# A change to a kernel

A Trainium2 kernel in Tile for eight cores. Each change is traced through the code before it is run; then its result is given, and at the end why.

## The inputs

From the reference program:

~~~python
kernel_name = 'mk_sandwich_d1_jaxref_r4_6f7050'
~~~

The reference program's inputs, by name, type and shape, before any split over the cores:

~~~text
L0_attn_x: bfloat16 [2, 2048, 256]
L0_attn_w_qkv: bfloat16 [256, 768]
L0_attn_w_proj: bfloat16 [256, 256]
L0_attn_q_gamma: bfloat16 [16]
L0_attn_q_beta: bfloat16 [16]
L0_attn_k_gamma: bfloat16 [16]
L0_attn_k_beta: bfloat16 [16]
L0_ffn_router_w: bfloat16 [8, 256]
L0_ffn_experts_bias: bfloat16 [8]
L0_ffn_w1: bfloat16 [8, 256, 512]
L0_ffn_w3: bfloat16 [8, 256, 512]
L0_ffn_w2: bfloat16 [8, 512, 256]
L0_ffn_sw1: bfloat16 [1, 256, 512]
L0_ffn_sw3: bfloat16 [1, 256, 512]
L0_ffn_sw2: bfloat16 [1, 512, 256]
~~~

## The kernel

This version passes the check below.

~~~python
import concourse.bass as bass
import concourse.tile as tile
from concourse import mybir
from concourse.masks import make_identity
F32 = mybir.dt.float32
BF = mybir.dt.bfloat16
U32 = mybir.dt.uint32
ALU = mybir.AluOpType
ACTF = mybir.ActivationFunctionType
AX = mybir.AxisListType
EPS = 1e-5
P = 128
NB = 4
NT = 16
H = 16
D = 16
C = 256
E = 9
HID = 512
def input_shard_spec():
    return {"L0_attn_x": ("core_a", None, None)}
def kernel(tc, ins, outs):
    nc = tc.nc
    out = outs[0]
    x = ins["L0_attn_x"]
    V, S, G, PE, SY = nc.vector, nc.scalar, nc.gpsimd, nc.tensor, nc.sync
    from contextlib import ExitStack
    with ExitStack() as ctx:
        const = ctx.enter_context(tc.sbuf_pool(name="const", bufs=1))
        work = ctx.enter_context(tc.sbuf_pool(name="work", bufs=2))
        small = ctx.enter_context(tc.sbuf_pool(name="small", bufs=4))
        ptp = ctx.enter_context(tc.sbuf_pool(name="ptp", bufs=4))
        pss = ctx.enter_context(tc.psum_pool(name="pss", bufs=2))
        psa = ctx.enter_context(tc.psum_pool(name="psa", bufs=1))
        psm = ctx.enter_context(tc.psum_pool(name="psm", bufs=3))
        pid = SY.partition_id()
        wqkv = const.tile([P, 2, 768], BF, name="wqkv")
        S.dma_start(out=wqkv[:], in_=ins["L0_attn_w_qkv"][:, :].rearrange("(c p) n -> p c n", p=P))
        xt = []
        for j in range(4):
            t = const.tile([P, 4, C], BF, name=f"x{j}")
            off = ((pid + j) % 4) * 512
            SY.dma_start(out=t[:], in_=x[0, bass.ds(off, 512), :].rearrange("(p n) d -> p n d", n=4))
            xt.append(t)
        gq = const.tile([P, D], BF, name="gq")
        bq = const.tile([P, D], BF, name="bq")
        gk = const.tile([P, D], BF, name="gk")
        S.dma_start(out=gq[:], in_=ins["L0_attn_q_gamma"][:].partition_broadcast(P))
        S.dma_start(out=bq[:], in_=ins["L0_attn_q_beta"][:].partition_broadcast(P))
        S.dma_start(out=gk[:], in_=ins["L0_attn_k_gamma"][:].partition_broadcast(P))
        ebias = const.tile([P, 8], BF, name="ebias")
        S.dma_start(out=ebias[:], in_=ins["L0_ffn_experts_bias"][:].partition_broadcast(P))
        rw = const.tile([8, C], BF, name="rw")
        S.dma_start(out=rw[:], in_=ins["L0_ffn_router_w"][:, :])
        wp = const.tile([P, 2, C], BF, name="wp")
        S.dma_start(out=wp[:], in_=ins["L0_attn_w_proj"][:, :].rearrange("(c p) n -> p c n", p=P))
        ident = const.tile([P, P], BF, name="ident")
        make_identity(nc, ident[:])
        cen = const.tile([P, 2, P], BF, name="cen")
        V.memset(cen[:], -1.0 / C)
        V.tensor_tensor(cen[:, 0, :], cen[:, 0, :], ident[:], ALU.add)
        nhalf = const.tile([P, 1], F32, name="nhalf")
        G.memset(nhalf[:], -0.5)
        iota8 = const.tile([P, 8], F32, name="iota8")
        G.iota(iota8[:], [[1, 8]], base=0, channel_multiplier=0, allow_small_or_imprecise_dtypes=True)
        tiny = const.tile([P, 1], F32, name="tiny")
        G.memset(tiny[:], 1e-12)
        KT = const.tile([P, 4, 2048], BF, name="KT")
        QT = const.tile([P, 4, 512], BF, name="QT")
        VA = const.tile([P, NT, H, D + 1], BF, name="VA")
        G.memset(VA[:, :, :, D], 1.0)
        kaug = [const.tile([P, H, 32], BF, name=f"kaug{i}") for i in range(2)]
        qaug = [const.tile([P, H, 32], BF, name=f"qaug{i}") for i in range(2)]
        for i in range(2):
            V.memset(kaug[i][:].bitcast(U32), 0)
            V.memset(kaug[i][:, :, D], 1.0)
            V.memset(qaug[i][:].bitcast(U32), 0)
        wc = const.tile([P, 2, 768], BF, name="wc")
        for co in range(2):
            for (lo, n) in ((0, 512), (512, 256)):
                pw = psm.tile([P, 512], F32, name="m")
                for ci in range(2):
                    PE.matmul(pw[:, :n], lhsT=cen[:, 0 if ci == co else 1, :], rhs=wqkv[:, ci, lo:lo + n],
                              start=ci == 0, stop=ci == 1)
                if lo == 0:
                    mw = small.tile([P, 32], F32, name="mw")
                    V.tensor_reduce(mw[:], pw[:].rearrange("p (h d) -> p h d", d=D), AX.X, ALU.add)
                    mw2 = small.tile([P, 32], F32, name="mw2")
                    V.tensor_scalar(mw2[:], mw[:], 1.0 / D, None, ALU.mult)
                    V.tensor_tensor(wc[:, co, :512].rearrange("p (h d) -> p h d", d=D),
                                    pw[:].rearrange("p (h d) -> p h d", d=D),
                                    mw2[:].unsqueeze(2).broadcast_to([P, 32, D]), ALU.subtract)
                else:
                    S.copy(wc[:, co, 512:], pw[:, :256])
        qa = const.tile([P, D], F32, name="qa")
        qb = const.tile([P, D], F32, name="qb")
        V.scalar_tensor_tensor(qa[:], gq[:], 0.25, gk[:], ALU.mult, ALU.mult)
        V.scalar_tensor_tensor(qb[:], bq[:], 0.25, gk[:], ALU.mult, ALU.mult)
        rwT = const.tile([P, 2, 8], BF, name="rwT")
        prw = psm.tile([P, 2, 8], BF, name="m")
        for c in range(2):
            PE.transpose(prw[:, c, :], rw[:, c * P:(c + 1) * P], ident[:8, :8])
        V.tensor_copy(rwT[:], prw[:])
        def rstd_act(dst, src):
            l = small.tile(list(src.shape), F32, name="lnv")
            S.activation(l[:], src, ACTF.Ln)
            S.activation(dst, l[:], ACTF.Exp, scale=-0.5)
        def keys(tb):
            j, n = tb // 4, tb % 4
            xs = xt[j][:, n, :]
            st = small.tile([P, 6], F32, name="st")
            V.bn_stats(st[:], xs)
            mv = small.tile([P, 2], F32, name="mv")
            V.bn_aggr(mv[:], st[:])
            ex = small.tile([P, 1], F32, name="ex")
            V.tensor_scalar(ex[:], mv[:, 1:2], EPS, EPS, ALU.add, ALU.mult)
            px = psm.tile([P, 2, P], BF, name="m")
            for c in range(2):
                PE.transpose(px[:, c, :], xs[:, c * P:(c + 1) * P], ident[:])
            xT = work.tile([P, 2, P], BF, name="xT")
            V.tensor_copy(xT[:], px[:])
            pk = psm.tile([P, 512], F32, name="m")
            for c in range(2):
                PE.matmul(pk[:], lhsT=xT[:, c, :], rhs=wc[:, c, 256:768], start=c == 0, stop=c == 1)
            sq = work.tile([P, C], F32, name="sq")
            S.activation(sq[:], pk[:, :C], ACTF.Square)
            own = tb < NB
            vr = small.tile([P, H + 1], F32, name="vr")
            ss = small.tile([P, H], F32, name="ss")
            V.tensor_reduce(ss[:], sq[:].rearrange("p (h d) -> p h d", d=D), AX.X, ALU.add)
            V.tensor_scalar(vr[:, :H], ss[:], 1.0 / D, ex[:], ALU.mult, ALU.add)
            V.tensor_scalar(vr[:, H:], mv[:, 1:2], EPS, None, ALU.add)
            rs = small.tile([P, H + 1], F32, name="rs")
            rstd_act(rs[:], vr[:])
            ka = kaug[tb % 2]
            V.tensor_tensor(ka[:, :, :D], pk[:, :C].rearrange("p (h d) -> p h d", d=D),
                            rs[:, :H].unsqueeze(2).broadcast_to([P, H, D]), ALU.mult)
            V.tensor_scalar(VA[:, tb, :, :D], pk[:, C:].rearrange("p (h d) -> p h d", d=D), rs[:, H:], None, ALU.mult)
            pt = psm.tile([P, 4, P], BF, name="m")
            for g in range(4):
                PE.transpose(pt[:, g, :], ka[:, 4 * g:4 * g + 4, :].rearrange("p h d -> p (h d)"), ident[:])
            V.tensor_copy(KT[:, :, tb * P:(tb + 1) * P], pt[:])
            if own:
                pq = psm.tile([P, 512], F32, name="m")
                for c in range(2):
                    PE.matmul(pq[:, :C], lhsT=xT[:, c, :], rhs=wc[:, c, :256], start=c == 0, stop=c == 1)
                sq = work.tile([P, C], F32, name="sq")
                S.activation(sq[:], pq[:, :C], ACTF.Square)
                ss = small.tile([P, H], F32, name="ss")
                V.tensor_reduce(ss[:], sq[:].rearrange("p (h d) -> p h d", d=D), AX.X, ALU.add)
                vq = small.tile([P, H], F32, name="vq")
                V.tensor_scalar(vq[:], ss[:], 1.0 / D, ex[:], ALU.mult, ALU.add)
                rq = small.tile([P, H], F32, name="rq")
                rstd_act(rq[:], vq[:])
                q1 = work.tile([P, H, D], F32, name="q1")
                V.tensor_tensor(q1[:], pq[:, :C].rearrange("p (h d) -> p h d", d=D),
                                rq[:].unsqueeze(2).broadcast_to([P, H, D]), ALU.mult)
                G.tensor_tensor(q1[:], q1[:], qa[:].unsqueeze(1).broadcast_to([P, H, D]), ALU.mult)
                G.tensor_tensor(q1[:], q1[:], qb[:].unsqueeze(1).broadcast_to([P, H, D]), ALU.add)
                qt = qaug[tb % 2]
                V.tensor_copy(qt[:, :, :D], q1[:])
                q2 = work.tile([P, H, D], F32, name="q2")
                S.activation(q2[:], q1[:], ACTF.Square)
                n2 = small.tile([P, H], F32, name="n2")
                V.tensor_reduce(n2[:], q2[:], AX.X, ALU.add)
                ln2 = small.tile([P, H], F32, name="ln2")
                S.activation(ln2[:], n2[:], ACTF.Ln, scale=16.0, bias=tiny[:])
                mb = small.tile([P, H], F32, name="mb")
                S.activation(mb[:], ln2[:], ACTF.Exp, scale=0.5)
                V.tensor_scalar(qt[:, :, D], mb[:], -1.0, None, ALU.mult)
                pt = psm.tile([P, 4, P], BF, name="m")
                for g in range(4):
                    PE.transpose(pt[:, g, :], qt[:, 4 * g:4 * g + 4, :].rearrange("p h d -> p (h d)"), ident[:])
                V.tensor_copy(QT[:, :, tb * P:(tb + 1) * P], pt[:])
        w1 = const.tile([P, E, 2, HID], BF, name="w1")
        w3 = const.tile([P, E, 2, HID], BF, name="w3")
        w2 = const.tile([P, E, 4, C], BF, name="w2")
        def load_expert(e):
            if e == 8:
                a, b, c = ins["L0_ffn_sw1"][0, :, :], ins["L0_ffn_sw3"][0, :, :], ins["L0_ffn_sw2"][0, :, :]
            else:
                a, b, c = ins["L0_ffn_w1"][e, :, :], ins["L0_ffn_w3"][e, :, :], ins["L0_ffn_w2"][e, :, :]
            SY.dma_start(out=w1[:, e], in_=a.rearrange("(c p) h -> p c h", p=P))
            SY.dma_start(out=w3[:, e], in_=b.rearrange("(c p) h -> p c h", p=P))
            SY.dma_start(out=w2[:, e], in_=c.rearrange("(k p) d -> p k d", p=P))
        def attn_tb(n, tb, av):
            for p in range(2):
                s = pss.tile([P, 1024], F32, name="s")
                for g in range(4):
                    for b in range(2):
                        r = 2 * p + b
                        PE.matmul(s[:, b * 512 + g * P:b * 512 + (g + 1) * P],
                                  lhsT=KT[32 * r:32 * r + 32, g, tb * P:(tb + 1) * P],
                                  rhs=QT[32 * r:32 * r + 32, g, n * P:(n + 1) * P], start=True, stop=True)
                pt = ptp.tile([P, 1024], BF, name="pt")
                S.activation(pt[:], s[:], ACTF.Exp)
                for b in range(2):
                    for g in range(4):
                        h = 4 * g + 2 * p + b
                        PE.matmul(av[:, h, :], lhsT=pt[:, b * 512 + g * P:b * 512 + (g + 1) * P],
                                  rhs=VA[:, tb, h, :], start=(tb == 0 and p == 0 and b == 0 and g == 0),
                                  stop=(tb == NT - 1), skip_group_check=True)
        def rstd_pool(dst, var):
            ve = small.tile([P, 1], F32, name="ve")
            G.tensor_scalar(ve[:], var, EPS, None, ALU.add)
            G.tensor_tensor(dst, ve[:], nhalf[:], ALU.pow)
        def ln_stats(src):
            st = small.tile([P, 6], F32, name="lst")
            V.bn_stats(st[:], src)
            mv = small.tile([P, 2], F32, name="lmv")
            V.bn_aggr(mv[:], st[:])
            rs = small.tile([P, 1], F32, name="lrs")
            rstd_pool(rs[:], mv[:, 1:2])
            return mv, rs
        def moe(n, av):
            rec = small.tile([P, H], F32, name="rec")
            V.reciprocal(rec[:], av[:, :, D])
            o = work.tile([P, H, D], BF, name="o")
            V.tensor_tensor(o[:], av[:, :, :D], rec[:].unsqueeze(2).broadcast_to([P, H, D]), ALU.mult)
            po = psm.tile([P, 2, P], BF, name="m")
            for c in range(2):
                PE.transpose(po[:, c, :], o[:, 8 * c:8 * c + 8, :].rearrange("p h d -> p (h d)"), ident[:])
            oT = work.tile([P, 2, P], BF, name="oT")
            V.tensor_copy(oT[:], po[:])
            pp = psm.tile([P, 512], F32, name="m")
            for c in range(2):
                PE.matmul(pp[:, :C], lhsT=oT[:, c, :], rhs=wp[:, c, :], start=c == 0, stop=c == 1)
            mv, rs = ln_stats(pp[:, :C])
            t = work.tile([P, C], F32, name="t")
            V.tensor_scalar(t[:], pp[:, :C], mv[:, 0:1], rs[:], ALU.subtract, ALU.mult)
            x1 = work.tile([P, C], F32, name="x1")
            V.tensor_tensor(x1[:], t[:], xt[0][:, n, :], ALU.add)
            mv, rs = ln_stats(x1[:])
            xn = work.tile([P, C], F32, name="xn")
            V.tensor_scalar(xn[:], x1[:], mv[:, 0:1], rs[:], ALU.subtract, ALU.mult)
            xh = work.tile([P, 2, C], BF, name="xh")
            V.tensor_copy(xh[:, 0, :], xn[:])
            V.tensor_tensor(xh[:, 1, :], xn[:], xh[:, 0, :], ALU.subtract)
            px = psm.tile([P, 4, P], BF, name="m")
            for i in range(2):
                for c in range(2):
                    PE.transpose(px[:, 2 * i + c, :], xh[:, i, c * P:(c + 1) * P], ident[:])
            xT = work.tile([P, 4, P], BF, name="x2T")
            V.tensor_copy(xT[:], px[:])
            yield
            pl = psm.tile([P, 512], F32, name="m")
            for i in range(4):
                PE.matmul(pl[:, :8], lhsT=xT[:, i, :], rhs=rwT[:, i % 2, :], start=i == 0, stop=i == 3)
            lg = small.tile([P, 8], F32, name="lg")
            V.tensor_tensor(lg[:], pl[:, :8], ebias[:], ALU.add)
            mx = small.tile([P, 8], F32, name="mx")
            V.max(mx[:], lg[:])
            ix = small.tile([P, 8], U32, name="ix")
            V.max_index(ix[:], mx[:], lg[:])
            ixf = small.tile([P, 2], F32, name="ixf")
            V.tensor_copy(ixf[:], ix[:, 0:2])
            dl = small.tile([P, 1], F32, name="dl")
            V.tensor_tensor(dl[:], mx[:, 0:1], mx[:, 1:2], ALU.subtract)
            th0 = small.tile([P, 1], F32, name="th0")
            S.activation(th0[:], dl[:], ACTF.Tanh, scale=0.5)
            wa = small.tile([P, 1], F32, name="wa")
            V.tensor_scalar(wa[:], th0[:], 1.0, 0.25, ALU.add, ALU.mult)
            wb = small.tile([P, 1], F32, name="wb")
            V.tensor_scalar(wb[:], wa[:], -1.0, 0.5, ALU.mult, ALU.add)
            cw1 = small.tile([P, 8], F32, name="cw1")
            V.tensor_scalar(cw1[:], iota8[:], ixf[:, 0:1], wa[:], ALU.is_equal, ALU.mult)
            cw2 = small.tile([P, 8], F32, name="cw2")
            V.tensor_scalar(cw2[:], iota8[:], ixf[:, 1:2], wb[:], ALU.is_equal, ALU.mult)
            cw = small.tile([P, 8], F32, name="cw")
            V.tensor_tensor(cw[:], cw1[:], cw2[:], ALU.add)
            yield
            acc = work.tile([P, C], F32, name="acc")
            for ei, e in enumerate([8] + list(range(8))):
                h = work.tile([P, 4, P], BF, name="h")
                for half in range(2):
                    gu = psm.tile([P, 2, 2, P], F32, name="m")
                    for wi, w in enumerate((w1, w3)):
                        for k in range(2):
                            hb = 2 * half + k
                            for c in range(2):
                                PE.matmul(gu[:, wi, k, :], lhsT=w[:, e, c, hb * P:(hb + 1) * P], rhs=xT[:, c, :],
                                          start=c == 0, stop=c == 1)
                    th = work.tile([P, 2, P], F32, name="th")
                    S.activation(th[:], gu[:, 0], ACTF.Tanh, scale=0.5)
                    sg = work.tile([P, 2, P], F32, name="sg")
                    V.scalar_tensor_tensor(sg[:], th[:], 1.0, gu[:, 0], ALU.add, ALU.mult)
                    V.tensor_tensor(h[:, 2 * half:2 * half + 2, :], sg[:], gu[:, 1], ALU.mult)
                    yield
                py = psm.tile([P, 512], F32, name="m")
                for k in range(4):
                    PE.matmul(py[:, :C], lhsT=h[:, k, :], rhs=w2[:, e, k, :], start=k == 0, stop=k == 3)
                if ei == 0:
                    V.tensor_scalar(acc[:], py[:, :C], 0.5, None, ALU.mult)
                else:
                    V.scalar_tensor_tensor(acc[:], py[:, :C], cw[:, e:e + 1], acc[:], ALU.mult, ALU.add)
            mv, rs = ln_stats(acc[:])
            t = work.tile([P, C], F32, name="t")
            V.tensor_scalar(t[:], acc[:], mv[:, 0:1], rs[:], ALU.subtract, ALU.mult)
            mine = work.tile([P, C], BF, name="mine")
            V.tensor_tensor(mine[:], t[:], x1[:], ALU.add)
            every = work.tile([P, 8, C], BF, name="every", bufs=4)
            with tc.collective(replica_groups=[list(range(8))], shared_outs=[every[:]], sems=1) as cc:
                (recv,) = cc.sems
                cc.remote_dma_broadcast_einops(every[:], mine[:], remote_sem=recv, repeat="R p f -> S p R f")
                cc.wait_inc(recv, 16, acquire=[every[:]])
            SY.dma_start(out=out[:, :, :].flatten().rearrange("(r p n d) -> n p r d", r=8, p=P, n=4)[n], in_=every[:])
        prev = None
        for n in range(NB):
            av = psa.tile([P, H, D + 1], F32, name="av")
            for tb in range(NT):
                if n == 0:
                    if tb == 0:
                        keys(0)
                    if tb + 1 < NT:
                        keys(tb + 1)
                    if tb >= 4 and tb - 4 < E:
                        load_expert([8, 0, 1, 2, 3, 4, 5, 6, 7][tb - 4])
                attn_tb(n, tb, av)
                if prev is not None:
                    for _ in range(2 if tb < 6 else 1):
                        next(prev, None)
            if prev is not None:
                for _ in prev:
                    pass
            prev = moe(n, av)
        for _ in prev:
            pass
~~~

## The check

Each version is built for the chip and then run in the instruction-level simulator with its race detector on. The run must end, and the outputs must be finite and agree with the reference within bounds. A version can fail by a data race, a semaphore race, a deadlock, NaN or inf, wrong values, a read of memory that it has not written, or a refusal by the build. The simulator fills memory that was never written with NaN and refuses most reads of bytes that still belong to an earlier tile. Tile gives a tile its slot at its first write; tiles of one tag take their slots in the order in which the code first writes them, while other ready work may be reordered; a deadlock over slots is found when the kernel is built.

## Change 1, to the kernel above

~~~diff
--- before.py
+++ after.py
@@ -2,12 +2,16 @@
 import concourse.tile as tile
 from concourse import mybir
 from concourse.masks import make_identity
+from contextlib import ExitStack
 F32 = mybir.dt.float32
 BF = mybir.dt.bfloat16
+HF = mybir.dt.float16
 U32 = mybir.dt.uint32
+I32 = mybir.dt.int32
 ALU = mybir.AluOpType
 ACTF = mybir.ActivationFunctionType
 AX = mybir.AxisListType
+ET = mybir.EngineType
 EPS = 1e-5
 P = 128
 NB = 4
@@ -17,6 +21,7 @@
 C = 256
 E = 9
 HID = 512
+RSQRT_MAGIC = float(0x5F3759DF)
 def input_shard_spec():
     return {"L0_attn_x": ("core_a", None, None)}
 def kernel(tc, ins, outs):
@@ -24,7 +29,6 @@
     out = outs[0]
     x = ins["L0_attn_x"]
     V, S, G, PE, SY = nc.vector, nc.scalar, nc.gpsimd, nc.tensor, nc.sync
-    from contextlib import ExitStack
     with ExitStack() as ctx:
         const = ctx.enter_context(tc.sbuf_pool(name="const", bufs=1))
         work = ctx.enter_context(tc.sbuf_pool(name="work", bufs=2))
@@ -32,7 +36,8 @@
         ptp = ctx.enter_context(tc.sbuf_pool(name="ptp", bufs=4))
         pss = ctx.enter_context(tc.psum_pool(name="pss", bufs=2))
         psa = ctx.enter_context(tc.psum_pool(name="psa", bufs=1))
-        psm = ctx.enter_context(tc.psum_pool(name="psm", bufs=3))
+        psg = ctx.enter_context(tc.psum_pool(name="psg", bufs=2))
+        psy = ctx.enter_context(tc.psum_pool(name="psy", bufs=1))
         pid = SY.partition_id()
         wqkv = const.tile([P, 2, 768], BF, name="wqkv")
         S.dma_start(out=wqkv[:], in_=ins["L0_attn_w_qkv"][:, :].rearrange("(c p) n -> p c n", p=P))
@@ -48,133 +53,156 @@
         S.dma_start(out=gq[:], in_=ins["L0_attn_q_gamma"][:].partition_broadcast(P))
         S.dma_start(out=bq[:], in_=ins["L0_attn_q_beta"][:].partition_broadcast(P))
         S.dma_start(out=gk[:], in_=ins["L0_attn_k_gamma"][:].partition_broadcast(P))
-        ebias = const.tile([P, 8], BF, name="ebias")
-        S.dma_start(out=ebias[:], in_=ins["L0_ffn_experts_bias"][:].partition_broadcast(P))
-        rw = const.tile([8, C], BF, name="rw")
-        S.dma_start(out=rw[:], in_=ins["L0_ffn_router_w"][:, :])
-        wp = const.tile([P, 2, C], BF, name="wp")
-        S.dma_start(out=wp[:], in_=ins["L0_attn_w_proj"][:, :].rearrange("(c p) n -> p c n", p=P))
         ident = const.tile([P, P], BF, name="ident")
         make_identity(nc, ident[:])
+        identh = const.tile([P, P], HF, name="identh")
+        V.tensor_copy(identh[:], ident[:])
         cen = const.tile([P, 2, P], BF, name="cen")
         V.memset(cen[:], -1.0 / C)
         V.tensor_tensor(cen[:, 0, :], cen[:, 0, :], ident[:], ALU.add)
+        KT = const.tile([P, 4, 2048], HF, name="KT")
+        QT = const.tile([P, 4, 512], HF, name="QT")
+        VA = const.tile([P, NT, H, D + 1], HF, name="VA")
+        kaug = [const.tile([P, H, 32], HF, name=f"kaug{i}") for i in range(2)]
+        qaug = const.tile([P, H, 32], HF, name="qaug")
+        for t in kaug + [qaug]:
+            G.memset(t[:].bitcast(U32), 0)
+        for i in range(2):
+            G.memset(kaug[i][:, :, D], 1.0)
+        G.memset(VA[:, :, :, D], 1.0)
         nhalf = const.tile([P, 1], F32, name="nhalf")
         G.memset(nhalf[:], -0.5)
         iota8 = const.tile([P, 8], F32, name="iota8")
         G.iota(iota8[:], [[1, 8]], base=0, channel_multiplier=0, allow_small_or_imprecise_dtypes=True)
-        tiny = const.tile([P, 1], F32, name="tiny")
-        G.memset(tiny[:], 1e-12)
-        KT = const.tile([P, 4, 2048], BF, name="KT")
-        QT = const.tile([P, 4, 512], BF, name="QT")
-        VA = const.tile([P, NT, H, D + 1], BF, name="VA")
-        G.memset(VA[:, :, :, D], 1.0)
-        kaug = [const.tile([P, H, 32], BF, name=f"kaug{i}") for i in range(2)]
-        qaug = [const.tile([P, H, 32], BF, name=f"qaug{i}") for i in range(2)]
-        for i in range(2):
-            V.memset(kaug[i][:].bitcast(U32), 0)
-            V.memset(kaug[i][:, :, D], 1.0)
-            V.memset(qaug[i][:].bitcast(U32), 0)
-        wc = const.tile([P, 2, 768], BF, name="wc")
+        wc = const.tile([P, 2, 768], HF, name="wc")
         for co in range(2):
             for (lo, n) in ((0, 512), (512, 256)):
-                pw = psm.tile([P, 512], F32, name="m")
+                pw = psg.tile([P, 512], F32, name="gu") if lo == 0 else psy.tile([P, 512], F32, name="y")
                 for ci in range(2):
                     PE.matmul(pw[:, :n], lhsT=cen[:, 0 if ci == co else 1, :], rhs=wqkv[:, ci, lo:lo + n],
                               start=ci == 0, stop=ci == 1)
                 if lo == 0:
+                    pwh = pw[:].rearrange("p (h d) -> p h d", d=D)
                     mw = small.tile([P, 32], F32, name="mw")
-                    V.tensor_reduce(mw[:], pw[:].rearrange("p (h d) -> p h d", d=D), AX.X, ALU.add)
-                    mw2 = small.tile([P, 32], F32, name="mw2")
-                    V.tensor_scalar(mw2[:], mw[:], 1.0 / D, None, ALU.mult)
-                    V.tensor_tensor(wc[:, co, :512].rearrange("p (h d) -> p h d", d=D),
-                                    pw[:].rearrange("p (h d) -> p h d", d=D),
-                                    mw2[:].unsqueeze(2).broadcast_to([P, 32, D]), ALU.subtract)
+                    V.tensor_reduce(mw[:], pwh, AX.X, ALU.add)
+                    V.scalar_tensor_tensor(wc[:, co, :512].rearrange("p (h d) -> p h d", d=D),
+                                           mw[:].unsqueeze(2).broadcast_to([P, 32, D]), -1.0 / D, pwh,
+                                           ALU.mult, ALU.add)
                 else:
                     S.copy(wc[:, co, 512:], pw[:, :256])
         qa = const.tile([P, D], F32, name="qa")
         qb = const.tile([P, D], F32, name="qb")
         V.scalar_tensor_tensor(qa[:], gq[:], 0.25, gk[:], ALU.mult, ALU.mult)
         V.scalar_tensor_tensor(qb[:], bq[:], 0.25, gk[:], ALU.mult, ALU.mult)
-        rwT = const.tile([P, 2, 8], BF, name="rwT")
-        prw = psm.tile([P, 2, 8], BF, name="m")
-        for c in range(2):
-            PE.transpose(prw[:, c, :], rw[:, c * P:(c + 1) * P], ident[:8, :8])
-        V.tensor_copy(rwT[:], prw[:])
-        def rstd_act(dst, src):
-            l = small.tile(list(src.shape), F32, name="lnv")
-            S.activation(l[:], src, ACTF.Ln)
-            S.activation(dst, l[:], ACTF.Exp, scale=-0.5)
-        def keys(tb):
-            j, n = tb // 4, tb % 4
-            xs = xt[j][:, n, :]
-            st = small.tile([P, 6], F32, name="st")
-            V.bn_stats(st[:], xs)
-            mv = small.tile([P, 2], F32, name="mv")
-            V.bn_aggr(mv[:], st[:])
-            ex = small.tile([P, 1], F32, name="ex")
-            V.tensor_scalar(ex[:], mv[:, 1:2], EPS, EPS, ALU.add, ALU.mult)
-            px = psm.tile([P, 2, P], BF, name="m")
+        am = small.tile([P, 1], F32, name="am")
+        V.tensor_reduce(am[:], qa[:], AX.X, ALU.max, apply_absolute_value=True)
+        bm = small.tile([P, 1], F32, name="bm")
+        V.tensor_reduce(bm[:], qb[:], AX.X, ALU.add, apply_absolute_value=True)
+        negm = const.tile([P, 1], F32, name="negm")
+        V.tensor_scalar(am[:], am[:], 4.0, bm[:], ALU.mult, ALU.add)
+        V.tensor_scalar(negm[:], am[:], -4.0, None, ALU.mult)
+        V.tensor_copy(qaug[:, :, D], negm[:].broadcast_to([P, H]))
+        def rsqrt(dst, v, shape):
+            y = small.tile(shape, F32, name="ry")
+            V.tensor_scalar(y[:].bitcast(I32), v.bitcast(I32), -0.5, RSQRT_MAGIC, ALU.mult, ALU.add)
+            for it in range(3):
+                a = small.tile(shape, F32, name="ra")
+                V.scalar_tensor_tensor(a[:], y[:], -0.5, y[:], ALU.mult, ALU.mult)
+                V.tensor_tensor(a[:], a[:], v, ALU.mult)
+                y2 = small.tile(shape, F32, name="ry")
+                V.scalar_tensor_tensor(dst if it == 2 else y2[:], a[:], 1.5, y[:], ALU.add, ALU.mult)
+                y = y2
+        mvs = const.tile([P, NT, 2], F32, name="mvs")
+        exs = const.tile([P, NT], F32, name="exs")
+        def stats(j):
+            for n in range(4):
+                st = small.tile([P, 6], F32, name="st")
+                V.bn_stats(st[:], xt[j][:, n, :])
+                V.bn_aggr(mvs[:, 4 * j + n, :], st[:])
+            V.tensor_scalar(exs[:, 4 * j:4 * j + 4], mvs[:, 4 * j:4 * j + 4, 1], EPS, EPS, ALU.add, ALU.mult)
+        xTs = {}
+        def xpose(pr):
+            px = psy.tile([P, 2, 2, P], BF, name="y")
+            for i in range(2):
+                tb = 2 * pr + i
+                for c in range(2):
+                    PE.transpose(px[:, c, i, :], xt[tb // 4][:, tb % 4, c * P:(c + 1) * P], ident[:])
+            xT = const.tile([P, 2, 2, P], BF, name=f"xTo{pr}") if pr < 2 else work.tile([P, 2, 2, P], BF, name="xT")
+            V.tensor_copy(xT[:], px[:])
+            xTs[pr] = xT
+        def kpair(pr):
+            xpose(pr)
+            xT = xTs[pr]
+            yield
+            pk = []
+            sq = work.tile([P, 2, C], F32, name="sq")
+            for i in range(2):
+                t = psg.tile([P, 512], F32, name="gu")
+                for c in range(2):
+                    PE.matmul(t[:], lhsT=xT[:, c, i, :], rhs=wc[:, c, 256:768], start=c == 0, stop=c == 1)
+                S.activation(sq[:, i, :], t[:, :C], ACTF.Square)
+                pk.append(t)
+            vr = small.tile([P, 2, H + 1], F32, name="vr")
+            ss = small.tile([P, 2, H], F32, name="ss")
+            V.tensor_reduce(ss[:], sq[:].rearrange("p i (h d) -> p i h d", d=D), AX.X, ALU.add)
+            V.scalar_tensor_tensor(vr[:, :, :H], ss[:], 1.0 / D,
+                                   exs[:, 2 * pr:2 * pr + 2].unsqueeze(2).broadcast_to([P, 2, H]), ALU.mult, ALU.add)
+            V.tensor_scalar(vr[:, :, H], mvs[:, 2 * pr:2 * pr + 2, 1], EPS, None, ALU.add)
+            rs = small.tile([P, 2, H + 1], F32, name="rs")
+            rsqrt(rs[:], vr[:], [P, 2, H + 1])
+            yield
+            for i in range(2):
+                tb = 2 * pr + i
+                V.tensor_tensor(kaug[i][:, :, :D], pk[i][:, :C].rearrange("p (h d) -> p h d", d=D),
+                                rs[:, i, :H].unsqueeze(2).broadcast_to([P, H, D]), ALU.mult)
+                V.tensor_scalar(VA[:, tb, :, :D], pk[i][:, C:].rearrange("p (h d) -> p h d", d=D),
+                                rs[:, i, H:], None, ALU.mult)
+            yield
+            pt = psy.tile([P, 4, 2, P], HF, name="y")
+            for i in range(2):
+                for g in range(4):
+                    PE.transpose(pt[:, g, i, :], kaug[i][:, 4 * g:4 * g + 4, :].rearrange("p h d -> p (h d)"), identh[:])
+            V.tensor_copy(KT[:, :, pr * 256:(pr + 1) * 256].rearrange("p g (i t) -> p g i t", i=2), pt[:])
+            yield
+        def qblock(n, xT, i):
+            pq = psg.tile([P, 512], F32, name="gu")
             for c in range(2):
-                PE.transpose(px[:, c, :], xs[:, c * P:(c + 1) * P], ident[:])
-            xT = work.tile([P, 2, P], BF, name="xT")
-            V.tensor_copy(xT[:], px[:])
-            pk = psm.tile([P, 512], F32, name="m")
-            for c in range(2):
-                PE.matmul(pk[:], lhsT=xT[:, c, :], rhs=wc[:, c, 256:768], start=c == 0, stop=c == 1)
-            sq = work.tile([P, C], F32, name="sq")
-            S.activation(sq[:], pk[:, :C], ACTF.Square)
-            own = tb < NB
-            vr = small.tile([P, H + 1], F32, name="vr")
-            ss = small.tile([P, H], F32, name="ss")
+                PE.matmul(pq[:, :C], lhsT=xT[:, c, i, :], rhs=wc[:, c, :256], start=c == 0, stop=c == 1)
+            sq = work.tile([P, C], F32, name="sqq")
+            S.activation(sq[:], pq[:, :C], ACTF.Square)
+            ss = small.tile([P, H], F32, name="ssq")
             V.tensor_reduce(ss[:], sq[:].rearrange("p (h d) -> p h d", d=D), AX.X, ALU.add)
-            V.tensor_scalar(vr[:, :H], ss[:], 1.0 / D, ex[:], ALU.mult, ALU.add)
-            V.tensor_scalar(vr[:, H:], mv[:, 1:2], EPS, None, ALU.add)
-            rs = small.tile([P, H + 1], F32, name="rs")
-            rstd_act(rs[:], vr[:])
-            ka = kaug[tb % 2]
-            V.tensor_tensor(ka[:, :, :D], pk[:, :C].rearrange("p (h d) -> p h d", d=D),
-                            rs[:, :H].unsqueeze(2).broadcast_to([P, H, D]), ALU.mult)
-            V.tensor_scalar(VA[:, tb, :, :D], pk[:, C:].rearrange("p (h d) -> p h d", d=D), rs[:, H:], None, ALU.mult)
-            pt = psm.tile([P, 4, P], BF, name="m")
+            vq = small.tile([P, H], F32, name="vq")
+            V.tensor_scalar(vq[:], ss[:], 1.0 / D, exs[:, n:n + 1], ALU.mult, ALU.add)
+            rq = small.tile([P, H], F32, name="rq")
+            rsqrt(rq[:], vq[:], [P, H])
+            q1 = work.tile([P, H, D], F32, name="q1")
+            V.tensor_tensor(q1[:], pq[:, :C].rearrange("p (h d) -> p h d", d=D),
+                            rq[:].unsqueeze(2).broadcast_to([P, H, D]), ALU.mult)
+            yield
+            V.tensor_tensor(q1[:], q1[:], qa[:].unsqueeze(1).broadcast_to([P, H, D]), ALU.mult)
+            V.tensor_tensor(qaug[:, :, :D], q1[:], qb[:].unsqueeze(1).broadcast_to([P, H, D]), ALU.add)
+            pt = psy.tile([P, 4, P], HF, name="y")
             for g in range(4):
-                PE.transpose(pt[:, g, :], ka[:, 4 * g:4 * g + 4, :].rearrange("p h d -> p (h d)"), ident[:])
-            V.tensor_copy(KT[:, :, tb * P:(tb + 1) * P], pt[:])
-            if own:
-                pq = psm.tile([P, 512], F32, name="m")
-                for c in range(2):
-                    PE.matmul(pq[:, :C], lhsT=xT[:, c, :], rhs=wc[:, c, :256], start=c == 0, stop=c == 1)
-                sq = work.tile([P, C], F32, name="sq")
-                S.activation(sq[:], pq[:, :C], ACTF.Square)
-                ss = small.tile([P, H], F32, name="ss")
-                V.tensor_reduce(ss[:], sq[:].rearrange("p (h d) -> p h d", d=D), AX.X, ALU.add)
-                vq = small.tile([P, H], F32, name="vq")
-                V.tensor_scalar(vq[:], ss[:], 1.0 / D, ex[:], ALU.mult, ALU.add)
-                rq = small.tile([P, H], F32, name="rq")
-                rstd_act(rq[:], vq[:])
-                q1 = work.tile([P, H, D], F32, name="q1")
-                V.tensor_tensor(q1[:], pq[:, :C].rearrange("p (h d) -> p h d", d=D),
-                                rq[:].unsqueeze(2).broadcast_to([P, H, D]), ALU.mult)
-                G.tensor_tensor(q1[:], q1[:], qa[:].unsqueeze(1).broadcast_to([P, H, D]), ALU.mult)
-                G.tensor_tensor(q1[:], q1[:], qb[:].unsqueeze(1).broadcast_to([P, H, D]), ALU.add)
-                qt = qaug[tb % 2]
-                V.tensor_copy(qt[:, :, :D], q1[:])
-                q2 = work.tile([P, H, D], F32, name="q2")
-                S.activation(q2[:], q1[:], ACTF.Square)
-                n2 = small.tile([P, H], F32, name="n2")
-                V.tensor_reduce(n2[:], q2[:], AX.X, ALU.add)
-                ln2 = small.tile([P, H], F32, name="ln2")
-                S.activation(ln2[:], n2[:], ACTF.Ln, scale=16.0, bias=tiny[:])
-                mb = small.tile([P, H], F32, name="mb")
-                S.activation(mb[:], ln2[:], ACTF.Exp, scale=0.5)
-                V.tensor_scalar(qt[:, :, D], mb[:], -1.0, None, ALU.mult)
-                pt = psm.tile([P, 4, P], BF, name="m")
-                for g in range(4):
-                    PE.transpose(pt[:, g, :], qt[:, 4 * g:4 * g + 4, :].rearrange("p h d -> p (h d)"), ident[:])
-                V.tensor_copy(QT[:, :, tb * P:(tb + 1) * P], pt[:])
+                PE.transpose(pt[:, g, :], qaug[:, 4 * g:4 * g + 4, :].rearrange("p h d -> p (h d)"), identh[:])
+            V.tensor_copy(QT[:, :, n * P:(n + 1) * P], pt[:])
+            yield
+        ebias = const.tile([P, 8], BF, name="ebias")
+        rw = const.tile([8, C], BF, name="rw")
+        rwT = const.tile([P, 2, 8], HF, name="rwT")
+        wp = const.tile([P, 2, C], BF, name="wp")
         w1 = const.tile([P, E, 2, HID], BF, name="w1")
         w3 = const.tile([P, E, 2, HID], BF, name="w3")
         w2 = const.tile([P, E, 4, C], BF, name="w2")
+        def load_misc():
+            SY.dma_start(out=wp[:], in_=ins["L0_attn_w_proj"][:, :].rearrange("(c p) n -> p c n", p=P))
+            SY.dma_start(out=ebias[:], in_=ins["L0_ffn_experts_bias"][:].partition_broadcast(P))
+            SY.dma_start(out=rw[:], in_=ins["L0_ffn_router_w"][:, :])
+        def router_w():
+            prw = psy.tile([P, 2, 8], BF, name="y")
+            for c in range(2):
+                PE.transpose(prw[:, c, :], rw[:, c * P:(c + 1) * P], ident[:8, :8])
+            V.tensor_copy(rwT[:], prw[:])
         def load_expert(e):
             if e == 8:
                 a, b, c = ins["L0_ffn_sw1"][0, :, :], ins["L0_ffn_sw3"][0, :, :], ins["L0_ffn_sw2"][0, :, :]
@@ -183,46 +211,52 @@
             SY.dma_start(out=w1[:, e], in_=a.rearrange("(c p) h -> p c h", p=P))
             SY.dma_start(out=w3[:, e], in_=b.rearrange("(c p) h -> p c h", p=P))
             SY.dma_start(out=w2[:, e], in_=c.rearrange("(k p) d -> p k d", p=P))
-        def attn_tb(n, tb, av):
-            for p in range(2):
-                s = pss.tile([P, 1024], F32, name="s")
+        avs = {}
+        def qk(i):
+            n, tb, p = i // 32, (i // 2) % 16, i % 2
+            s = pss.tile([P, 1024], F32, name="s")
+            for g in range(4):
+                for b in range(2):
+                    r = 2 * p + b
+                    PE.matmul(s[:, b * 512 + g * P:b * 512 + (g + 1) * P],
+                              lhsT=KT[32 * r:32 * r + 32, g, tb * P:(tb + 1) * P],
+                              rhs=QT[32 * r:32 * r + 32, g, n * P:(n + 1) * P], start=True, stop=True)
+            return s
+        def av(i, pt):
+            n, tb, p = i // 32, (i // 2) % 16, i % 2
+            if i % 32 == 0:
+                avs[n] = psa.tile([P, H, D + 1], F32, name="av")
+            a = avs[n]
+            for b in range(2):
                 for g in range(4):
-                    for b in range(2):
-                        r = 2 * p + b
-                        PE.matmul(s[:, b * 512 + g * P:b * 512 + (g + 1) * P],
-                                  lhsT=KT[32 * r:32 * r + 32, g, tb * P:(tb + 1) * P],
-                                  rhs=QT[32 * r:32 * r + 32, g, n * P:(n + 1) * P], start=True, stop=True)
-                pt = ptp.tile([P, 1024], BF, name="pt")
-                S.activation(pt[:], s[:], ACTF.Exp)
-                for b in range(2):
-                    for g in range(4):
-                        h = 4 * g + 2 * p + b
-                        PE.matmul(av[:, h, :], lhsT=pt[:, b * 512 + g * P:b * 512 + (g + 1) * P],
-                                  rhs=VA[:, tb, h, :], start=(tb == 0 and p == 0 and b == 0 and g == 0),
-                                  stop=(tb == NT - 1), skip_group_check=True)
-        def rstd_pool(dst, var):
-            ve = small.tile([P, 1], F32, name="ve")
-            G.tensor_scalar(ve[:], var, EPS, None, ALU.add)
-            G.tensor_tensor(dst, ve[:], nhalf[:], ALU.pow)
+                    h = 4 * g + 2 * p + b
+                    PE.matmul(a[:, h, :], lhsT=pt[:, b * 512 + g * P:b * 512 + (g + 1) * P],
+                              rhs=VA[:, tb, h, :], start=(i % 32 == 0 and b == 0 and g == 0),
+                              stop=(tb == NT - 1), skip_group_check=True)
         def ln_stats(src):
             st = small.tile([P, 6], F32, name="lst")
             V.bn_stats(st[:], src)
             mv = small.tile([P, 2], F32, name="lmv")
             V.bn_aggr(mv[:], st[:])
+            ve = small.tile([P, 1], F32, name="ve")
+            G.tensor_scalar(ve[:], mv[:, 1:2], EPS, None, ALU.add)
             rs = small.tile([P, 1], F32, name="lrs")
-            rstd_pool(rs[:], mv[:, 1:2])
+            G.tensor_tensor(rs[:], ve[:], nhalf[:], ALU.pow)
             return mv, rs
-        def moe(n, av):
+        def moe(n):
+            a = avs[n]
             rec = small.tile([P, H], F32, name="rec")
-            V.reciprocal(rec[:], av[:, :, D])
-            o = work.tile([P, H, D], BF, name="o")
-            V.tensor_tensor(o[:], av[:, :, :D], rec[:].unsqueeze(2).broadcast_to([P, H, D]), ALU.mult)
-            po = psm.tile([P, 2, P], BF, name="m")
+            V.reciprocal(rec[:], a[:, :, D])
+            o = work.tile([P, H, D], HF, name="o")
+            V.tensor_tensor(o[:], a[:, :, :D], rec[:].unsqueeze(2).broadcast_to([P, H, D]), ALU.mult)
+            yield
+            po = psy.tile([P, 2, P], HF, name="y")
             for c in range(2):
-                PE.transpose(po[:, c, :], o[:, 8 * c:8 * c + 8, :].rearrange("p h d -> p (h d)"), ident[:])
-            oT = work.tile([P, 2, P], BF, name="oT")
+                PE.transpose(po[:, c, :], o[:, 8 * c:8 * c + 8, :].rearrange("p h d -> p (h d)"), identh[:])
+            oT = work.tile([P, 2, P], HF, name="oT")
             V.tensor_copy(oT[:], po[:])
-            pp = psm.tile([P, 512], F32, name="m")
+            yield
+            pp = psy.tile([P, 512], F32, name="y")
             for c in range(2):
                 PE.matmul(pp[:, :C], lhsT=oT[:, c, :], rhs=wp[:, c, :], start=c == 0, stop=c == 1)
             mv, rs = ln_stats(pp[:, :C])
@@ -230,22 +264,21 @@
             V.tensor_scalar(t[:], pp[:, :C], mv[:, 0:1], rs[:], ALU.subtract, ALU.mult)
             x1 = work.tile([P, C], F32, name="x1")
             V.tensor_tensor(x1[:], t[:], xt[0][:, n, :], ALU.add)
+            yield
+            yield
             mv, rs = ln_stats(x1[:])
-            xn = work.tile([P, C], F32, name="xn")
+            xn = work.tile([P, C], HF, name="xn")
             V.tensor_scalar(xn[:], x1[:], mv[:, 0:1], rs[:], ALU.subtract, ALU.mult)
-            xh = work.tile([P, 2, C], BF, name="xh")
-            V.tensor_copy(xh[:, 0, :], xn[:])
-            V.tensor_tensor(xh[:, 1, :], xn[:], xh[:, 0, :], ALU.subtract)
-            px = psm.tile([P, 4, P], BF, name="m")
+            yield
+            px = psy.tile([P, 2, P], HF, name="y")
+            for c in range(2):
+                PE.transpose(px[:, c, :], xn[:, c * P:(c + 1) * P], identh[:])
+            xT = work.tile([P, 2, P], HF, name="x2T")
+            V.tensor_copy(xT[:], px[:])
+            yield
+            pl = psy.tile([P, 512], F32, name="y")
             for i in range(2):
-                for c in range(2):
-                    PE.transpose(px[:, 2 * i + c, :], xh[:, i, c * P:(c + 1) * P], ident[:])
-            xT = work.tile([P, 4, P], BF, name="x2T")
-            V.tensor_copy(xT[:], px[:])
-            yield
-            pl = psm.tile([P, 512], F32, name="m")
-            for i in range(4):
-                PE.matmul(pl[:, :8], lhsT=xT[:, i, :], rhs=rwT[:, i % 2, :], start=i == 0, stop=i == 3)
+                PE.matmul(pl[:, :8], lhsT=xT[:, i, :], rhs=rwT[:, i, :], start=i == 0, stop=i == 1)
             lg = small.tile([P, 8], F32, name="lg")
             V.tensor_tensor(lg[:], pl[:, :8], ebias[:], ALU.add)
             mx = small.tile([P, 8], F32, name="mx")
@@ -256,43 +289,56 @@
             V.tensor_copy(ixf[:], ix[:, 0:2])
             dl = small.tile([P, 1], F32, name="dl")
             V.tensor_tensor(dl[:], mx[:, 0:1], mx[:, 1:2], ALU.subtract)
-            th0 = small.tile([P, 1], F32, name="th0")
-            S.activation(th0[:], dl[:], ACTF.Tanh, scale=0.5)
-            wa = small.tile([P, 1], F32, name="wa")
-            V.tensor_scalar(wa[:], th0[:], 1.0, 0.25, ALU.add, ALU.mult)
-            wb = small.tile([P, 1], F32, name="wb")
-            V.tensor_scalar(wb[:], wa[:], -1.0, 0.5, ALU.mult, ALU.add)
-            cw1 = small.tile([P, 8], F32, name="cw1")
-            V.tensor_scalar(cw1[:], iota8[:], ixf[:, 0:1], wa[:], ALU.is_equal, ALU.mult)
-            cw2 = small.tile([P, 8], F32, name="cw2")
-            V.tensor_scalar(cw2[:], iota8[:], ixf[:, 1:2], wb[:], ALU.is_equal, ALU.mult)
-            cw = small.tile([P, 8], F32, name="cw")
-            V.tensor_tensor(cw[:], cw1[:], cw2[:], ALU.add)
-            yield
+            wts = {}
+            def weights():
+                th0 = small.tile([P, 1], F32, name="th0")
+                S.activation(th0[:], dl[:], ACTF.Tanh, scale=0.5)
+                wa = small.tile([P, 1], F32, name="wa")
+                V.tensor_scalar(wa[:], th0[:], 1.0, 0.25, ALU.add, ALU.mult)
+                wb = small.tile([P, 1], F32, name="wb")
+                V.tensor_scalar(wb[:], wa[:], -1.0, 0.5, ALU.mult, ALU.add)
+                cw1 = small.tile([P, 8], F32, name="cw1")
+                V.tensor_scalar(cw1[:], iota8[:], ixf[:, 0:1], wa[:], ALU.is_equal, ALU.mult)
+                cw2 = small.tile([P, 8], F32, name="cw2")
+                V.tensor_scalar(cw2[:], iota8[:], ixf[:, 1:2], wb[:], ALU.is_equal, ALU.mult)
+                cw = small.tile([P, 8], F32, name="cw")
+                V.tensor_tensor(cw[:], cw1[:], cw2[:], ALU.add)
+                wts["cw"] = cw
             acc = work.tile([P, C], F32, name="acc")
-            for ei, e in enumerate([8] + list(range(8))):
+            def down(ei, e, h):
+                py = psy.tile([P, 512], F32, name="y")
+                for k in range(4):
+                    PE.matmul(py[:, :C], lhsT=h[:, k, :], rhs=w2[:, e, k, :], start=k == 0, stop=k == 3)
+                if ei == 0:
+                    V.tensor_scalar(acc[:], py[:, :C], 0.5, None, ALU.mult)
+                else:
+                    V.scalar_tensor_tensor(acc[:], py[:, :C], wts["cw"][:, e:e + 1], acc[:], ALU.mult, ALU.add)
+            order = [8] + list(range(8))
+            pend = None
+            for ei, e in enumerate(order):
                 h = work.tile([P, 4, P], BF, name="h")
                 for half in range(2):
-                    gu = psm.tile([P, 2, 2, P], F32, name="m")
+                    gu = psg.tile([P, 2, 2, P], F32, name="gu")
                     for wi, w in enumerate((w1, w3)):
                         for k in range(2):
                             hb = 2 * half + k
                             for c in range(2):
                                 PE.matmul(gu[:, wi, k, :], lhsT=w[:, e, c, hb * P:(hb + 1) * P], rhs=xT[:, c, :],
                                           start=c == 0, stop=c == 1)
+                    if half == 1 and pend is not None:
+                        down(*pend)
+                        pend = None
                     th = work.tile([P, 2, P], F32, name="th")
                     S.activation(th[:], gu[:, 0], ACTF.Tanh, scale=0.5)
+                    if ei == 0 and half == 0:
+                        weights()
                     sg = work.tile([P, 2, P], F32, name="sg")
                     V.scalar_tensor_tensor(sg[:], th[:], 1.0, gu[:, 0], ALU.add, ALU.mult)
                     V.tensor_tensor(h[:, 2 * half:2 * half + 2, :], sg[:], gu[:, 1], ALU.mult)
                     yield
-                py = psm.tile([P, 512], F32, name="m")
-                for k in range(4):
-                    PE.matmul(py[:, :C], lhsT=h[:, k, :], rhs=w2[:, e, k, :], start=k == 0, stop=k == 3)
-                if ei == 0:
-                    V.tensor_scalar(acc[:], py[:, :C], 0.5, None, ALU.mult)
-                else:
-                    V.scalar_tensor_tensor(acc[:], py[:, :C], cw[:, e:e + 1], acc[:], ALU.mult, ALU.add)
+                pend = (ei, e, h)
+            yield
+            down(*pend)
             mv, rs = ln_stats(acc[:])
             t = work.tile([P, C], F32, name="t")
             V.tensor_scalar(t[:], acc[:], mv[:, 0:1], rs[:], ALU.subtract, ALU.mult)
@@ -304,24 +350,57 @@
                 cc.remote_dma_broadcast_einops(every[:], mine[:], remote_sem=recv, repeat="R p f -> S p R f")
                 cc.wait_inc(recv, 16, acquire=[every[:]])
             SY.dma_start(out=out[:, :, :].flatten().rearrange("(r p n d) -> n p r d", r=8, p=P, n=4)[n], in_=every[:])
-        prev = None
-        for n in range(NB):
-            av = psa.tile([P, H, D + 1], F32, name="av")
-            for tb in range(NT):
-                if n == 0:
-                    if tb == 0:
-                        keys(0)
-                    if tb + 1 < NT:
-                        keys(tb + 1)
-                    if tb >= 4 and tb - 4 < E:
-                        load_expert([8, 0, 1, 2, 3, 4, 5, 6, 7][tb - 4])
-                attn_tb(n, tb, av)
-                if prev is not None:
-                    for _ in range(2 if tb < 6 else 1):
-                        next(prev, None)
-            if prev is not None:
-                for _ in prev:
-                    pass
-            prev = moe(n, av)
-        for _ in prev:
-            pass
+        def drain(gen):
+            for _ in gen:
+                pass
+        stats(0)
+        k0 = kpair(0)
+        next(k0)
+        q0 = qblock(0, xTs[0], 0)
+        next(k0)
+        next(q0)
+        drain(q0)
+        drain(k0)
+        load_misc()
+        def phase0_side():
+            for pr in range(1, 8):
+                if pr % 2 == 0:
+                    stats(pr // 2)
+                yield from kpair(pr)
+                load_expert([8, 0, 1, 2, 3, 4, 5][pr - 1])
+            yield from qblock(1, xTs[0], 1)
+            router_w()
+            load_expert(6)
+            load_expert(7)
+            yield
+        total = NB * 32
+        with tc.manual_schedule(engines={ET.PE, ET.Activation}):
+            side = phase0_side()
+            extra = []
+            s_next = qk(0)
+            pts = {}
+            for i in range(total):
+                s_cur = s_next
+                if i + 1 < total:
+                    s_next = qk(i + 1)
+                pt = ptp.tile([P, 1024], BF, name="pt")
+                S.activation(pt[:], s_cur[:], ACTF.Exp)
+                pts[i] = pt
+                for _ in range(2 if i < 2 else 1):
+                    next(side, None)
+                if i - 1 in pts:
+                    av(i - 1, pts.pop(i - 1))
+                if i % 32 == 31 and i + 1 < total:
+                    av(i, pts.pop(i))
+                    drain(side)
+                    n = i // 32
+                    side = moe(n)
+                    if n + 2 < NB:
+                        def chain(m, q):
+                            yield from m
+                            yield from q
+                        side = chain(qblock(n + 2, xTs[1], n), side)
+            if total - 1 in pts:
+                av(total - 1, pts.pop(total - 1))
+            drain(side)
+            drain(moe(NB - 1))
~~~

### Trace

1. Hunks in order:
 - Constants: HF, I32, ET and RSQRT_MAGIC are added and the ExitStack import moves.
 - Pools: `psm` (3 bufs) becomes `psg` (2, tag "gu") and `psy` (1, tag "y").
 - KT, QT, VA, kaug, qaug and wc become fp16, `identh` is new, and one `qaug` replaces two.
 - A constant shift `negm` replaces the per-row shift.
 - `rsqrt` on Vector replaces Ln/Exp.
 - `stats`, `xpose`, `kpair` and `qblock` replace `keys`. Router and projection loads move into `load_misc` and `router_w`.
 - `attn_tb` splits into `qk` and `av`.
 - `moe` gets more yields, a single fp16 `xn`, and a delayed `down`.
 - The driver is a 128-trip loop under `manual_schedule` for PE and Activation.

2. PSUM space. `s` is 1024 fp32 = 4096 B, two banks, times 2 bufs = 4. `av` is 16·17·4 = 1088 B, one bank. "gu" is at most 2048 B, times 2 = 2. "y" peaks at 2048 B (`[P,4,2,P]` fp16, or 512 fp32) = 1. The total is exactly 8 banks, the chip's count. SBUF shrinks or grows by small amounts.

3. Is KT written before `qk` reads it? `kpair` has four yields and writes KT before the fourth. `qk(4pr)` is issued at the head of trip 4pr-1. By then trips 0..4pr-2 have advanced the side 4pr+1 times (two extra from `2 if i < 2`). Pairs 1..pr need 4pr advances. pr=1: 5 against 4. pr=4: 17 against 16. pr=7: 29 against 28. One to spare each time. VA is written a step before KT and read later by `av`.

4. QT. Block 0 is written by `drain(q0)` before the loop. Block 1: `qblock(1, ...)` finishes at advance 30, and `qk(32)` comes at the head of trip 31, after 33 advances. Blocks 2 and 3 come through `chain` at trips 32-33 and 64-65, well before `qk(64)` and `qk(96)`. `xTs[1]` with i=0 and 1 holds blocks 2 and 3. `xTs[0]` and `xTs[1]` are const tiles with their own names, so later pairs do not recycle them.

5. Statistics. `stats(0)` fills columns 0..3 for pairs 0 and 1; pr=2, 4, 6 call `stats(1)`, `stats(2)`, `stats(3)` before `kpair(pr)`, so pairs 3, 5, 7 are covered too. Experts loaded are 8, 0..5, then 6 and 7: all nine. `router_w` runs at advance 31 or in the drain at trip 31, before any `moe`.

6. Deadlock on "gu" before the loop? `next(k0)` takes both slots for `pk`, then `next(q0)` writes a third "gu" tile while the readers of `pk` stand later, in `drain(k0)`. Those readers are Vector writes of kaug and VA. They depend on `rs` and `pk`, not on `pq` nor on a "y" tile. This part is outside `manual_schedule`, so Vector may run them first and release the slot. The "y" order is px, q's pt, k's pt; q's pt waits for pq, then k's pt follows. No cycle.

7. Deadlock on `av` inside the loop? `psa` has one slot. At trip 33 `av(32, ...)` first writes `avs[1]`, while `moe(0)`'s reads of `avs[0]` are traced from trip 34, because the chain runs `qblock(2)` first. PE is held in written order, so PE stops at `av(32)` until `V.reciprocal(rec[:], a[:, :, D])` and the write of `o` are done. These need only `av(31)`, already earlier on PE, and slots in "rec" and "o". Vector is not in the manual set. PE resumes after them; no cycle. Trip 65 repeats the pattern; at trip 96 the side is `moe(2)` itself, whose reads come before `av(96)` in the code.

8. Other slots under the fixed PE/ACT order. `qk(i+1)` needs the slot that `Exp(i-1)` frees, earlier in order. In `moe`, `down` writes "y" between the gu matmuls and Tanh; its previous "y" reader is earlier on Vector. `down` for ei=0 happens at ei=1, half 1; h's third tile at ei=2 reuses h(0), already read. `wts["cw"]` is set at ei=0 and first read at ei=2, when `down` handles the second expert. `pts` holds at most two against 4 bufs. The trip-31 special case pops 31, so trip 32 skips `av(31)`. The last pop is 127 after the loop.

9. Is accumulation in the `av` bank right? `start` is set only at i%32==0, b=0, g=0. The Trainium skill's PSUM page says this clears the bank's bits, so other heads' first matmuls overwrite in disjoint columns. PE order is kept, so that first matmul is first.

10. `rsqrt`. The bits of v as int32 become fp32, times -0.5 plus 1597463007, then back to int32. The vector page of the Trainium skill says integers are exact only below 2^24; the rounding is about 64 units of the bit pattern, harmless for a seed. Then `a = -0.5·y²·v`, `y·(a+1.5)`, three times: error falls from 3e-2 to far below 1e-6. Inputs are positive through EPS terms. The third `y2` tile is never written or read, so takes no slot.

11. The softmax shift. k has norm at most 4 and q' at most `4·max|qa| + sum|qb|`; `negm` is minus four times that, so exponents do not exceed zero beyond rounding. The same shift multiplies numerator and denominator, cancelling. With gammas near one the shift is about 4, and exp stays far from fp32 underflow. pt is bf16 with fp32's range.

12. Operands. Transposes write the input dtype: `ident` with bf16, `identh` with fp16. Matmuls mix bf16 and fp16 (`xT` with `wc`, `pt` with VA, `w1` with `xT`). The Trainium skill does not state a ban on that mix; neither operand is fp32. Each `scalar_tensor_tensor` has at most one PSUM tensor. GpSimd touches SBUF only: `ve` reads `mv`, and `rs` reads `ve` and `nhalf`. Zero memsets of kaug and qaug precede the 1.0 and `negm` columns.

13. Router precision. The hi/lo bf16 pair becomes one fp16 `xn`, about 11 bits. The attention branch now has fp16 operands in several places where it had bf16. A rare near-tie flip in top-2 is possible, but earlier bf16 rounding already allowed that.

14. Weighing. No certain fault was found. The riskiest access is `av(32)` on the single `psa` slot; it closes because `V.reciprocal(rec[:], a[:, :, D])` needs nothing after `av(31)` on PE. Remaining doubts are the mixed 16-bit matmuls at the build and router ties. The forecast is a pass.

Verdict before the run: it passes the check (chance of passing: 77 in 100).

### Result

The version passed the check.

## Why change 1 passed

A near version read memory that it had not written, or went out of bounds:

~~~text
concourse.bass_interp.WorkerFailure: Worker process crashed during simulation: 1 (exit code 1), 2 (exit code 1), 3 (exit code 1), 4 (exit code 1), 5 (exit code 1), 6 (exit code 1), 7 (exit code 1), 8 (exit code 1)
Worker 1 raised RuntimeError: Attempt to read data for sbuf tensor KT_146 (id: 17) accessed memory that's uninitialized
(The other workers' errors are in this exception's `raised`, and on stderr.)
~~~

From that version to this one:

~~~diff
--- before.py
+++ after.py
@@ -128,5 +128,5 @@
                 for c in range(2):
                     PE.transpose(px[:, c, i, :], xt[tb // 4][:, tb % 4, c * P:(c + 1) * P], ident[:])
-            xT = work.tile([P, 2, 2, P], BF, name="xT")
+            xT = const.tile([P, 2, 2, P], BF, name=f"xTo{pr}") if pr < 2 else work.tile([P, 2, 2, P], BF, name="xT")
             V.tensor_copy(xT[:], px[:])
             xTs[pr] = xT
@@ -367,14 +367,7 @@
                 if pr % 2 == 0:
                     stats(pr // 2)
-                g = kpair(pr)
-                next(g)
-                if pr == 1:
-                    keep = [xTs[0], xTs[1]]
-                yield
-                for _ in g:
-                    yield
-                if pr == 1:
-                    yield from qblock(1, xTs[0], 1)
+                yield from kpair(pr)
                 load_expert([8, 0, 1, 2, 3, 4, 5][pr - 1])
+            yield from qblock(1, xTs[0], 1)
             router_w()
             load_expert(6)
@@ -394,5 +387,6 @@
                 S.activation(pt[:], s_cur[:], ACTF.Exp)
                 pts[i] = pt
-                next(side, None)
+                for _ in range(2 if i < 2 else 1):
+                    next(side, None)
                 if i - 1 in pts:
                     av(i - 1, pts.pop(i - 1))
@@ -406,5 +400,4 @@
                             yield from m
                             yield from q
-                        xpose(1) if n == 0 else None
                         side = chain(qblock(n + 2, xTs[1], n), side)
             if total - 1 in pts:
~~~

The place that could most easily have broken is the first read of each new KT column pair. `qk(4*pr)` is traced at the head of trip 4·pr−1. `kpair(pr)` writes KT just before its fourth yield, so pair pr needs 4·pr side advances.

In this version `for _ in range(2 if i < 2 else 1)` gives two extra advances and `yield from kpair(pr)` keeps pairs back to back. At that head 4·pr+1 advances are done: 5 against 4 for pair 1, 29 against 28 for pair 7. `qblock(1, ...)` now follows pair 7 and writes QT at advance 30, while `qk(32)` is traced after 33.

The near version made one `next(side, None)` per trip, hence 4·pr−1 advances: 3 against 4 at `qk(4)`. Its `qblock(1, ...)` after pair 1 added two yields, so later pairs needed 4·pr+2. Its message names `KT_146` as uninitialized; the reader is not named, but only `qk` reads KT, and with PE in written order `qk(4)` is the first whose columns are unwritten.

The deciding rule: dependencies are tracked from traced accesses, so a read traced before its write gets no wait on it, and the simulator refuses unwritten bytes in a matmul such as those of `qk`. The first half is supported by the code and the build's dependency tracking, the second by the message. With PE on a manual schedule, the late pair's transposes of `kaug` also follow that `qk`.

The trace in hindsight. Step 3 decided it: its counts of 5 against 4, 17 against 16 and 29 against 28 recount correctly, and where it finds one advance to spare, the near version was one short at pair 1 and three short from pair 2 on. Step 4's 30 against 33 also holds. Step 14 ranks the single `psa` slot at `av(32)` as riskiest, while the near version failed on KT, which step 3 had already closed. The run settles for the build and simulator the mixed bf16 and fp16 matmuls left open in step 12, and for the test's inputs the router ties of step 13. On a chip both are not run. Step 13's remark that earlier rounding already allowed a flip was a guess.

To carry over. Where generators feed a software-pipelined loop, count the advances completed when each read is traced against the advance that writes its bytes, for the first and last block; one advance too few puts the read ahead of its write.
